# A change to a kernel

A Trainium2 kernel in Tile for eight cores. Each change is traced through the code before it is run; then its result is given, and at the end why.

## The inputs

From the reference program:

~~~python
kernel_name = 'mk_prb_d1_jaxref_r4_d640e3'
~~~

The reference program's inputs, by name, type and shape, before any split over the cores:

~~~text
L0_attn_hidden_states: bfloat16 [16, 512, 256]
L0_attn_up_w: bfloat16 [512, 256]
L0_attn_gate_w: bfloat16 [512, 256]
L0_attn_conv_w: bfloat16 [512, 4]
L0_attn_conv_b: bfloat16 [512]
L0_attn_q_w: bfloat16 [64, 512]
L0_attn_k_w: bfloat16 [64, 512]
L0_attn_g_w: bfloat16 [64, 512]
L0_attn_g_b: bfloat16 [64]
L0_attn_tau_w: bfloat16 [64, 512]
L0_attn_tau_b: bfloat16 [64]
L0_attn_ig_w1: bfloat16 [16, 512]
L0_attn_ig_w2: bfloat16 [512, 16]
L0_attn_ig_b2: bfloat16 [512]
L0_attn_residual_weight: bfloat16 [512]
L0_attn_norm_weight: bfloat16 [512]
L0_attn_down_w: bfloat16 [256, 512]
L0_ffn_w1_w: bfloat16 [1024, 256]
L0_ffn_w1_s: bfloat16 [1024]
L0_ffn_w2_w: bfloat16 [1024, 256]
L0_ffn_w2_s: bfloat16 [1024]
L0_ffn_h1_w: bfloat16 [1024, 1024]
L0_ffn_h1_s: bfloat16 [1024]
L0_ffn_h2_w: bfloat16 [1024, 1024]
L0_ffn_h2_s: bfloat16 [1024]
L0_ffn_w3_w: bfloat16 [256, 1024]
L0_ffn_w3_s: bfloat16 [256]
~~~

## The kernel

This version passes the check below.

~~~python
import numpy as np
import ml_dtypes
from concourse import mybir
from concourse.bass import AP
BF = mybir.dt.bfloat16
F = mybir.dt.float32
U8 = mybir.dt.uint8
AF = mybir.ActivationFunctionType
OP = mybir.AluOpType
ALL8 = ("core_a", "core_b", "hbm")
def input_shard_spec():
    return {
        "L0_attn_hidden_states": (ALL8, None, None),
        "L0_ffn_w1_w": (ALL8, None),
        "L0_ffn_w2_w": (ALL8, None),
        "L0_ffn_h1_w": (ALL8, None),
        "L0_ffn_h2_w": (ALL8, None),
        "L0_ffn_w3_w": (None, ALL8),
    }
LEVELS_FINE = (16, 8, 4, 2, 1)
def _masks():
    m = np.zeros((128, 6, 32), np.uint8)
    j = np.arange(32)[:, None]
    i = np.arange(32)[None, :]
    for n, h in enumerate(LEVELS_FINE):
        ok = (j // (2 * h) == i // (2 * h)) & (j % (2 * h) < h) & (i % (2 * h) >= h)
        m[:, n, :] = np.tile(ok, (4, 1))
    m[:, 5, :] = np.tile(j == i, (4, 1))
    return m
def kernel(tc, ins, outs):
    nc = tc.nc
    V, G, S, T = nc.vector, nc.gpsimd, nc.scalar, nc.tensor
    A = lambda n: ins["L0_attn_" + n]
    W = lambda n: ins["L0_ffn_" + n]
    import contextlib
    with contextlib.ExitStack() as es:
        p = es.enter_context(tc.sbuf_pool(name="main", bufs=1))
        wk = es.enter_context(tc.sbuf_pool(name="work", bufs=2))
        pp = es.enter_context(tc.psum_pool(name="psum", bufs=1))
        def mm():
            return pp.tile([128, 512], F, tag="mm", bufs=6, name="mm")
        def tp(shape, dt):
            return pp.tile(shape, dt, tag="tp", bufs=2, name="tp")
        EN = mybir.EngineType
        es.enter_context(tc.manual_schedule(engines={EN.Activation, EN.DVE, EN.PE, EN.Pool, EN.SP}))
        ident = p.tile([128, 128], BF, name="ident")
        x_sb = p.tile([128, 8, 256], BF, name="x_sb")
        xv = A("hidden_states").rearrange("b (t p) d -> p b t d", p=128)
        w12 = p.tile([128, 2, 256], BF, name="w12")
        upw = p.tile([128, 4, 256], BF, name="upw", tag="sh0")
        h1w = p.tile([128, 1024], BF, name="h1w", tag="sh1")
        qkgt = p.tile([128, 2, 512], BF, name="qkgt", tag="sh2")
        gatew = p.tile([128, 4, 256], BF, name="gatew", tag="downT")
        ig1w = p.tile([16, 512], BF, name="ig1w")
        ig2w = p.tile([128, 4, 16], BF, name="ig2w")
        h2w = p.tile([128, 1024], BF, name="h2w", tag="sh4")
        w3w = p.tile([128, 2, 128], BF, name="w3w")
        downw = p.tile([128, 2, 512], BF, name="downw", tag="sh5")
        cwb = p.tile([128, 4, 4], BF, name="cwb")
        msk = p.tile([128, 6, 32], U8, name="msk")
        NA, NB = 22, 30
        vrowA = p.tile([NA, 128], BF, name="vrowA")
        vrowB = p.tile([NB, 128], BF, name="vrowB")
        off, vsrc = {}, {}
        for vrow, grp in ((vrowA, (("cb", A("conv_b"), 4), ("s1", W("w1_s"), 8), ("s2", W("w2_s"), 8), ("s3", W("w3_s"), 2))),
                          (vrowB, (("sh1", W("h1_s"), 8), ("sh2", W("h2_s"), 8), ("igb", A("ig_b2"), 4),
                                   ("rw", A("residual_weight"), 4), ("nw", A("norm_weight"), 4)))):
            r0 = 0
            for nm, src, n in grp:
                off[nm] = (vrow is vrowB, r0)
                vsrc[nm] = (vrow[r0:r0 + n, :], src.rearrange("(t p) -> t p", p=128))
                r0 += n
        for nm in ("g_b", "tau_b"):
            off[nm] = (True, r0)
            vsrc[nm] = (vrowB[r0:r0 + 1, :].rearrange("o (b k) -> o b k", b=2), A(nm).rearrange("(o b k) -> o b k", o=1, b=1).to_broadcast([1, 2, 64]))
            r0 += 1
        col = lambda nm, i=0: vecs[off[nm][0]][:, off[nm][1] + i:off[nm][1] + i + 1]
        Q, Q2 = nc.sync.dma_start, nc.scalar.dma_start
        Q3 = nc.gpsimd.dma_start
        Q(out=x_sb[:, 0:2, :], in_=xv[:, 0, 0:2])
        Q2(out=ident[:], in_=nc.inline_tensor(np.eye(128, dtype=ml_dtypes.bfloat16), name="identity_c")[:, :])
        Q(out=w12[:, 0], in_=W("w1_w")[:, :])
        Q2(out=w12[:, 1], in_=W("w2_w")[:, :])
        Q(out=x_sb[:, 2:4, :], in_=xv[:, 0, 2:4])
        Q(out=upw[:], in_=A("up_w").rearrange("(t p) i -> p t i", p=128))
        Q(out=x_sb[:, 4:8, :], in_=xv[:, 1])
        Q(out=h1w[:], in_=W("h1_w")[:, :])
        for k in ("s1", "s2", "cb", "s3"):
            Q3(out=vsrc[k][0], in_=vsrc[k][1])
        Q(out=cwb[:], in_=A("conv_w").rearrange("(t p) w -> p t w", p=128))
        for k in ("sh1", "sh2", "igb", "rw", "nw", "g_b", "tau_b"):
            Q(out=vsrc[k][0], in_=vsrc[k][1])
        Q(out=h2w[:], in_=W("h2_w")[:, :])
        Q(out=w3w[:], in_=W("w3_w").rearrange("(t p) c -> p t c", p=128))
        for n, nm in enumerate(("q_w", "k_w", "g_w", "tau_w")):
            Q(out=qkgt[64 * (n % 2):64 * (n % 2) + 64, n // 2, :], in_=A(nm)[:, :])
        Q(out=ig1w[:], in_=A("ig_w1")[:, :])
        Q(out=ig2w[:], in_=A("ig_w2").rearrange("(t p) r -> p t r", p=128))
        Q(out=gatew[:], in_=A("gate_w").rearrange("(t p) i -> p t i", p=128))
        Q(out=downw[:], in_=A("down_w").rearrange("(t p) d -> p t d", p=128))
        Q(out=msk[:], in_=nc.inline_tensor(_masks(), name="level_masks_c")[:, :, :])
        epsc = p.tile([128, 1], F, name="epsc")
        zeros = p.tile([128, 512], BF, name="zeros", tag="ksq")
        V.memset(zeros[:], 0.0)
        V.memset(epsc[:], 1e-5)
        S.preload_act_table_set("natural_log_exp_and_others")
        mhalf = p.tile([128, 8], F, name="mhalf")
        V.memset(mhalf[:], -0.5)
        lnc = p.tile([128, 1], F, name="lnc")
        V.memset(lnc[:], float(8 * np.log(2.0)))
        ones1 = p.tile([128, 2], BF, name="ones1")
        V.memset(ones1[:], 1.0)
        onesf = p.tile([128, 1], F, name="onesf")
        V.memset(onesf[:], 1.0)
        xT = p.tile([128, 4, 2, 516], BF, name="xT", tag="r2")
        V.memset(xT[:, :, :, 0:4], 0.0)
        ones_bd = p.tile([128, 128], BF, name="ones_bd")
        V.memset(ones_bd[:], 0.0)
        V.memset(ones_bd[0:64, 0:64], 1.0)
        V.memset(ones_bd[64:128, 64:128], 1.0)
        igA = p.tile([128, 4, 32], BF, name="igA")
        V.memset(igA[:], 0.0)
        igB = p.tile([128, 4, 4, 32], BF, name="igB")
        V.memset(igB[:], 0.0)
        fd = p.tile([128, 2, 4, 32], BF, name="fd")
        AT = p.tile([128, 2, 4, 512], BF, name="AT")
        G.memset(fd[:], 0.0)
        for b in range(2):
            base = AT[:, b, 0, 0:128]
            (ps_, pn_), (is_, in_) = base.ap
            G.memset(AP(base.tensor, base.offset, [(ps_, pn_), (640, 4), (is_, in_)]), 0.0)
        st = p.tile([128, 8, 6], F, name="st")
        mv = p.tile([128, 8, 2], F, name="mv")
        rstd = p.tile([128, 8], F, name="rstd")
        xn = p.tile([128, 8, 256], BF, name="xn", tag="sh8")
        xnT = p.tile([128, 2, 1024], BF, name="xnT")
        mA = p.tile([128, 4, 128], BF, name="mA")
        mB = p.tile([128, 8, 128], BF, name="mB", tag="sh6")
        mC = p.tile([128, 10, 128], BF, name="mC", tag="sh7")
        eA = p.tile([128, 8, 4, 128], BF, name="eA", tag="r1")
        eB = p.tile([128, 8, 8, 128], BF, name="eB", tag="r0")
        eC = p.tile([128, 8, 10, 128], BF, name="eC")
        shT = p.tile([128, 4, 2, 512], BF, name="shT")
        sg = p.tile([128, 4, 2, 512], BF, name="sg")
        hA = p.tile([128, 8, 1024], BF, name="hA")
        hB = p.tile([128, 8, 1024], BF, name="hB")
        vecs = [p.tile([128, NA], F, name="vecA"), p.tile([128, NB], F, name="vecB")]
        cw = p.tile([128, 4, 4], F, name="cw")
        gbh = p.tile([128, 5], F, name="gbh")
        def transposed(src, name, idx, eng):
            out = p.tile([128, 2, 512], BF, name=name)
            ps = tp([128, 2, 4, 128], BF)
            for a in range(2):
                for c in range(4):
                    T.transpose(ps[:, a, c, :], idx(src, a, c), ident[:])
            eng(out[:], ps[:].rearrange("p a c d -> p a (c d)"))
            return out
        def warm(n):
            ps = mm()
            for _ in range(n):
                T.matmul(ps[:], lhsT=zeros[:, 0:128], rhs=zeros[:], start=True, stop=True)
        def stat(*tiles):
            for t in tiles:
                V.bn_stats(st[:, t, :], x_sb[:, t, :])
            for t in tiles:
                V.bn_aggr(mv[:, t, :], st[:, t, :])
        def rstd_of(b):
            sl = slice(4 * b, 4 * b + 4)
            S.activation(rstd[:, sl], mv[:, sl, 1], AF.Ln, bias=epsc[:, 0:1])
            S.activation(rstd[:, sl], rstd[:, sl], AF.Exp, scale=-0.5)
        def vec_of(i, vrow, n):
            ps = tp([128, n], BF)
            T.transpose(ps[:], vrow[:], ident[0:n, 0:n])
            V.tensor_copy(vecs[i][:], ps[:])
        def normed(*tiles, E=V):
            for t in tiles:
                E.tensor_scalar(xn[:, t, :], x_sb[:, t, :], mv[:, t, 0:1], rstd[:, t:t + 1], op0=OP.subtract, op1=OP.mult)
        def xnT_of(b, e0, e1):
            for kt, e in ((0, e0), (1, e1)):
                ps = tp([128, 4, 128], BF)
                for t in range(4):
                    T.transpose(ps[:, t, :], xn[:, 4 * b + t, kt * 128:kt * 128 + 128], ident[:])
                e(xnT[:, kt, 512 * b:512 * b + 512], ps[:].rearrange("p t c -> p (t c)"))
        def up(t, b, ev):
            ps = mm()
            for kt in range(2):
                T.matmul(ps[:], lhsT=upT[:, kt, t * 128:t * 128 + 128], rhs=xnT[:, kt, b * 512:b * 512 + 512], start=kt == 0, stop=kt == 1)
            ev(xT[:, t, b, 4:516], ps[:])
        def gate(t, b):
            ps = mm()
            for kt in range(2):
                T.matmul(ps[:], lhsT=gateT[:, kt, t * 128:t * 128 + 128], rhs=xnT[:, kt, b * 512:b * 512 + 512], start=kt == 0, stop=kt == 1)
            th = p.tile([128, 512], F, name="th", tag=f"th{(t + b) % 2}")
            S.activation(th[:], ps[:], AF.Tanh, scale=0.5)
            V.scalar_tensor_tensor(sg[:, t, b, :], th[:], 1.0, ps[:], op0=OP.add, op1=OP.mult)
        cvs = {}
        def conv(t, E, b0=0, b1=2):
            if t not in cvs:
                cvs[t] = wk.tile([128, 2, 512], BF, name=f"c0_{t}", bufs=1)
            c0 = cvs[t][:, b0:b1]
            c1 = p.tile([128, b1 - b0, 512], BF, name="c1", tag="th0" if E is V else "th1")
            if E is G:
                E.tensor_scalar(c0, xT[:, t, b0:b1, 1:513], cw[:, t, 0:1], col("cb", t), op0=OP.mult, op1=OP.add)
            else:
                S.activation(c0, xT[:, t, b0:b1, 1:513], AF.Identity, bias=col("cb", t), scale=cw[:, t, 0:1])
            yield
            for j in range(1, 4):
                E.tensor_scalar(c1[:], xT[:, t, b0:b1, 1 + j:513 + j], cw[:, t, j:j + 1], 0.0, op0=OP.mult, op1=OP.add)
                yield
                E.tensor_tensor(c0, c0, c1[:], op=OP.add)
                yield
        def conv_silu(t):
            S.activation(shT[:, t], cvs[t][:], AF.Silu)
        def l1(b, m):
            pa, pb = mm(), mm()
            for w, ps in ((0, pa), (1, pb)):
                for kt in range(2):
                    T.matmul(ps[:], lhsT=eA[:, m, 2 * w + kt, :], rhs=xnT[:, kt, b * 512:b * 512 + 512], start=kt == 0, stop=kt == 1)
            sil = wk.tile([128, 512], BF, name="sil", bufs=3)
            S.activation(sil[:], pa[:], AF.Silu, scale=col("s1", m))
            V.scalar_tensor_tensor(hA[:, m, b * 512:b * 512 + 512], pb[:], col("s2", m), sil[:], op0=OP.mult, op1=OP.mult)
        def take(gen, n):
            for _ in range(n):
                if next(gen, 0) == 0:
                    return
        with tc.collective(replica_groups=[list(range(8))], shared_outs=[eA[:], eB[:], eC[:]], sems=3) as cc:
            def share(i, e, m):
                n = cc.remote_dma_broadcast_einops(e[:], m[:], remote_sem=cc.sems[i], repeat="R p f g -> S p R f g")
                cc.wait_inc(cc.sems[i], n, acquire=[e[:]])
            warm(6)
            ps = tp([128, 4, 128], BF)
            for n in range(4):
                T.transpose(ps[:, n, :], w12[:, n // 2, (n % 2) * 128:(n % 2) * 128 + 128], ident[:])
            S.copy(mA[:], ps[:])
            share(0, eA, mA)
            warm(2)
            stat(0, 1, 2, 3)
            rstd_of(0)
            normed(0, 1)
            normed(3, E=G)
            normed(2)
            stat(4, 5, 6)
            upT = transposed(upw, "upT", lambda s, a, c: s[:, c, a * 128:a * 128 + 128], S.copy)
            warm(2)
            pB = pp.tile([128, 8, 128], BF, tag="mm", bufs=6, name="mm")
            for n in range(8):
                T.transpose(pB[:, n, :], h1w[:, n * 128:n * 128 + 128], ident[:])
            xnT_of(0, S.copy, V.tensor_copy)
            warm(2)
            S.copy(mB[:], pB[:])
            stat(7)
            rstd_of(1)
            normed(4, 5, 6, 7)
            up(2, 0, S.copy)
            up(0, 0, S.copy)
            vec_of(0, vrowA, NA)
            V.tensor_copy(cw[:], cwb[:])
            up(1, 0, V.tensor_copy)
            up(3, 0, V.tensor_copy)
            S.preload_act_table_set("silu_and_others")
            xnT_of(1, V.tensor_copy, V.tensor_copy)
            l1(0, 0)
            l1(0, 1)
            cA, cB, cC = conv(2, G), conv(0, V), conv(1, V)
            up(2, 1, V.tensor_copy)
            up(0, 1, S.copy)
            share(1, eB, mB)
            take(cA, 2)
            l1(0, 2)
            take(cB, 1)
            up(1, 1, S.copy)
            up(3, 1, S.copy)
            take(cB, 2)
            l1(0, 3)
            take(cB, 1)
            take(cA, 2)
            for n in range(2):
                G.tensor_scalar(w3w[:, n, :], w3w[:, n, :], col("s3", n), None, op0=OP.mult)
            ps = tp([128, 8, 128], BF)
            for n in range(8):
                T.transpose(ps[:, n, :], h2w[:, n * 128:n * 128 + 128], ident[:])
            S.copy(mC[:, 0:8], ps[:])
            take(cA, 2)
            l1(0, 4)
            take(cB, 1)
            l1(0, 5)
            take(cB, 1)
            take(cC, 1)
            l1(0, 6)
            take(cB, 1)
            l1(0, 7)
            take(cC, 1)
            ps = tp([128, 2, 128], BF)
            for n in range(2):
                T.transpose(ps[:, n, :], w3w[:, n, :], ident[:])
            S.copy(mC[:, 8:10], ps[:])
            share(2, eC, mC)
            take(cA, 1)
        cD, cE = conv(3, G, 1, 2), conv(3, V, 0, 1)
        take(cD, 7)
        for m in range(8):
            l1(1, m)
            if m < 5:
                take(cC, 1)
            if m == 1:
                conv_silu(0)
            if m == 2:
                V.tensor_copy(igB[:, :, :, 0:16], ig2w[:].unsqueeze(2).to_broadcast([128, 4, 4, 16]))
            if m == 3:
                wT = transposed(qkgt, "wT", lambda s, a, c: s[:, a, c * 128:c * 128 + 128], S.copy)
            if m == 4:
                ps = tp([128, 4, 16], BF)
                for c_i in range(4):
                    T.transpose(ps[:, c_i, :], ig1w[:, c_i * 128:c_i * 128 + 128], ident[0:16, 0:16])
                S.copy(igA[:, :, 0:16], ps[:])
                take(cE, 1)
            if m in (5, 6):
                take(cE, 1)
            if m == 5:
                conv_silu(1)
            if m == 6:
                ig2T = p.tile([128, 512], BF, name="ig2T", tag="mA")
                ps = tp([128, 4, 128], BF)
                for c_i in range(4):
                    T.transpose(ps[:, c_i, :], igB[:, c_i].rearrange("p g r -> p (g r)"), ident[:])
                S.copy(ig2T[:], ps[:].rearrange("p c d -> p (c d)"))
                vec_of(1, vrowB, NB)
        take(cE, 4)
        V.tensor_scalar(gbh[:, 0:1], col("tau_b"), 0.5, None, op0=OP.mult)
        V.tensor_scalar(gbh[:, 1:5], vecs[1][:, off["igb"][1]:off["igb"][1] + 4], 0.5, None, op0=OP.mult)
        conv_silu(2)
        conv_silu(3)
        S.preload_act_table(AF.Gelu)
        hC = hA
        outb = p.tile([128, 8, 256], BF, name="outb", tag="sh8")
        acc = p.tile([128, 8, 256], F, name="acc")
        queue = []
        def hidden_group(src, dst, e, snm, m, t0, t1):
            def mms():
                ps = mm()
                for k in range(8):
                    T.matmul(ps[:, 0:t1 - t0], lhsT=e[:, m, k, :], rhs=src[:, k, t0:t1], start=k == 0, stop=k == 7)
                return ps
            return mms, lambda ps: S.activation(dst[:, m, t0:t1], ps[:, 0:t1 - t0], AF.Gelu, scale=col(snm, m))
        def final_group(tt):
            def mms():
                ps = mm()
                for k in range(8):
                    T.matmul(ps[:, 0:256], lhsT=hC[:, k, tt * 128:tt * 128 + 128], rhs=eC[:, k, 8:10, :].rearrange("p a c -> p (a c)"), start=k == 0, stop=k == 7)
                return ps
            return mms, lambda ps: V.tensor_add(outb[:, tt, :], ps[:, 0:256], acc[:, tt, :])
        gath = [p.tile([128, 8, n, 256], BF, name=f"gath{i}", tag=f"r{i}") for i, n in enumerate((4, 2, 2))]
        ov = outs[0].rearrange("(r b) (t p) d -> p r b t d", p=128, b=2)
        ccs = []
        def send(i, dst, t0, t1):
            if not ccs:
                ccs.append(es.enter_context(tc.collective(replica_groups=[list(range(8))], shared_outs=[g_[:] for g_ in gath], sems=4)))
            cc = ccs[0]
            n = cc.remote_dma_broadcast_einops(dst, outb[:, t0:t1, :], remote_sem=cc.sems[i], repeat="R p f g -> S p R f g")
            cc.wait_inc(cc.sems[i], n, acquire=[dst])
            for tt in range(t0, t1):
                nc.sync.dma_start(out=ov[:, :, tt // 4, tt % 4, :], in_=dst[:, :, tt - t0, :])
        def sender(group, *a):
            mms, ev = group
            def ev2(ps):
                ev(ps)
                send(*a)
            return mms, ev2
        def h1g(b, m):
            return hidden_group(hA, hB, eB, "sh1", m, 512 * b, 512 * b + 512)
        def h2g(m, t0, t1):
            return hidden_group(hB, hC, eC, "sh2", m, t0, t1)
        queue += [h1g(0, m) for m in range(8)] + [h1g(1, m) for m in range(4)] + [h2g(m, 0, 512) for m in range(8)]
        queue += [final_group(0), final_group(1), final_group(2), sender(final_group(3), 0, gath[0][:], 0, 4)]
        queue += [h1g(1, m) for m in range(4, 8)] + [h2g(m, 512, 768) for m in range(8)] + [h2g(0, 768, 1024)]
        queue += [final_group(4), sender(final_group(5), 1, gath[1][:], 4, 6)]
        queue += [h2g(m, 768, 1024) for m in range(1, 8)]
        queue += [sender(final_group(6), 2, gath[2][:, :, 0:1, :], 6, 7), sender(final_group(7), 3, gath[2][:, :, 1:2, :], 7, 8)]
        held = []
        def ffn(n=1, hold=False):
            for _ in range(min(n, len(queue))):
                mms, ev = queue.pop(0)
                ps = mms()
                held.append((ev, ps))
                if not hold:
                    release()
        def release():
            while held:
                ev, ps = held.pop(0)
                ev(ps)
        vtok = p.tile([128, 8, 512], BF, name="vtok")
        vT = p.tile([128, 4, 2, 512], BF, name="vT", tag="vx")
        zs = []
        def z_of(b):
            ps = tp([128, 512], F)
            for g_ in range(4):
                T.matmul(ps[32 * g_:32 * g_ + 32, :], lhsT=igA[:, g_, :], rhs=xT[:, g_, b, 4:516], start=True, stop=True, tile_position=(0, 32 * g_))
            z = wk.tile([128, 512], BF, name="z")
            V.tensor_copy(z[:], ps[:])
            zs.append(z)
        def value(t):
            for b in range(2):
                ps = mm()
                T.matmul(ps[:], lhsT=ig2T[:, t * 128:t * 128 + 128], rhs=zs[b][:], start=True, stop=True)
                th = p.tile([128, 512], F, name="th", tag=f"th{(t + b) % 2}")
                S.activation(th[:], ps[:], AF.Tanh, bias=gbh[:, 1 + t:2 + t], scale=0.5)
                V.scalar_tensor_tensor(vT[:, t, b, :], th[:], 1.0, xT[:, t, b, 4:516], op0=OP.add, op1=OP.mult)
        def vtok_of(b, tt):
            ps = tp([128, 2, 4, 128], BF)
            for d in range(2):
                for t in range(4):
                    T.transpose(ps[:, d, t, :], vT[:, t, b, (tt + d) * 128:(tt + d) * 128 + 128], ident[:])
            S.copy(vtok[:, 4 * b + tt:4 * b + tt + 2, :], ps[:].rearrange("p d t c -> p d (t c)"))
        tau = p.tile([128, 512], F, name="tau", tag="sh0")
        u = p.tile([128, 512], F, name="u", tag="sh1")
        g = p.tile([128, 512], F, name="g", tag="sh3")
        lg = p.tile([128, 512], F, name="lg", tag="sh6")
        gt = p.tile([128, 512], F, name="gt", tag="sh4")
        c = p.tile([128, 512], F, name="c", tag="sh2")
        kf = p.tile([128, 512], F, name="kf", tag="sh7")
        nn = p.tile([128, 512], F, name="nn")
        ksq = p.tile([128, 512], BF, name="ksq", tag="ksq")
        qs = p.tile([128, 512], BF, name="qs")
        kn = p.tile([128, 512], BF, name="kn")
        def proj(n):
            ps = mm()
            for kt in (0, 1, 3, 2):
                for b in range(2):
                    T.matmul(ps[64 * b:64 * b + 64, :], lhsT=wT[:, n // 2, kt * 128 + (n % 2) * 64:kt * 128 + (n % 2) * 64 + 64],
                             rhs=shT[:, kt, b, :], start=kt == 0, stop=kt == 2)
            return ps
        ffn(2, hold=True)
        pk = proj(1)
        pt = proj(3)
        release()
        V.tensor_copy(kf[:], pk[:])
        S.square(ksq[:], pk[:])
        S.activation(tau[:], pt[:], AF.Tanh, bias=gbh[:, 0:1], scale=0.5)
        S.preload_act_table(AF.Softplus)
        pg = proj(2)
        S.activation(g[:], pg[:], AF.Softplus, bias=col("g_b"))
        S.preload_act_table_set("natural_log_exp_and_others")
        pn = tp([128, 512], F)
        T.matmul(pn[:], lhsT=ones_bd[:], rhs=ksq[:], start=True, stop=True)
        pq = proj(0)
        V.tensor_scalar(tau[:], tau[:], 0.5, 0.5, op0=OP.mult, op1=OP.add)
        V.tensor_scalar(nn[:], pn[:], 1e-24, None, op0=OP.max)
        z_of(0)
        V.tensor_scalar(qs[:], pq[:], 0.5 * 64 ** -0.5, None, op0=OP.mult)
        V.tensor_mul(gt[:], g[:], tau[:])
        V.tensor_tensor_scan(c[:], onesf[:].to_broadcast([128, 512]), gt[:], 0.0, op0=OP.mult, op1=OP.add)
        V.tensor_scalar(lg[:], g[:], 2.0 ** -63, None, op0=OP.max)
        nref = p.tile([128, 3], F, name="nref")
        cr = c[:].rearrange("p (n w) -> p n w", w=128)
        V.tensor_scalar(nref[:], cr[:, 0:3, 127], -1.0, None, op0=OP.mult)
        V.tensor_scalar(u[:], pg[:], col("g_b"), None, op0=OP.add)
        S.activation(nn[:], nn[:], AF.Ln, scale=65536.0)
        S.activation(lg[:], lg[:], AF.Ln)
        ffn(6, hold=True)
        V.tensor_tensor(lg[:], lg[:], u[:], op=OP.min)
        V.tensor_mul(lg[:], lg[:], tau[:])
        V.scalar_tensor_tensor(lg[:], nn[:], -0.5, lg[:], op0=OP.mult, op1=OP.add)
        FINE = (64, 32, 16, 8, 4, 2, 1)
        X = {}
        xt_ = p.tile([128, 2, 512], BF, name="x_big")
        X[256], X[128] = xt_[:, 0], xt_[:, 1]
        dd, dpair, xpair = {}, {}, {}
        for i in range(0, 7, 2):
            n = min(2, 7 - i)
            dt_ = wk.tile([128, n, 512], mybir.dt.float16, name=f"d{i}", tag=f"c0_{i // 2}", bufs=1)
            xt_ = p.tile([128, n, 512], BF, name=f"x{i}", **({"tag": ("upT", None, "gateT", None, "wT")[i]} if i < 6 else {}))
            for k in range(n):
                dd[FINE[i + k]], X[FINE[i + k]] = dt_[:, k], xt_[:, k]
            dpair[i], xpair[i] = dt_, xt_
        def split(a, h):
            return a.rearrange("p (n two h) -> p n two h", two=2, h=h)
        def diff(h, E):
            cv, dv = split(c[:], h), split(dd[h], h)
            ref = cv[:, :, 0, h - 1:h].to_broadcast([128, 256 // h, h])
            E.tensor_tensor(dv[:, :, 0, :], cv[:, :, 0, :], ref, op=OP.subtract)
            E.tensor_tensor(dv[:, :, 1, :], ref, cv[:, :, 1, :], op=OP.subtract)
        for h in (16, 8, 4, 2, 1):
            diff(h, G)
        for h in (64, 32):
            diff(h, V)
        pos = lambda h, n, r: (X[h][:, 2 * h * n:2 * h * n + h], X[h][:, 2 * h * n + h:2 * h * n + 2 * h], nref[:, r:r + 1], cr[:, r, 127:128])
        for h, n, r in ((256, 0, 1), (128, 0, 0), (128, 1, 2)):
            k_, q_, nr, rf = pos(h, n, r)
            o = 2 * h * n
            S.activation(k_, c[:, o:o + h], AF.Exp, bias=nr)
            S.activation(q_, c[:, o + h:o + 2 * h], AF.Exp, bias=rf, scale=-1.0)
        S.activation(lg[:], lg[:], AF.Exp, bias=lnc[:, 0:1])
        V.tensor_mul(kn[:], kf[:], lg[:])
        S.activation(xpair[2][:], dpair[2][:], AF.Exp)
        S.activation(xpair[0][:], dpair[0][:], AF.Exp)
        S.activation(xpair[4][:], dpair[4][:], AF.Exp)
        S.activation(xpair[6][:], dpair[6][:], AF.Exp)
        S.preload_act_table(AF.Gelu)
        def scale_x(h):
            xv_ = split(X[h], h)
            V.tensor_mul(xv_[:, :, 0, :], xv_[:, :, 0, :], split(kn[:], h)[:, :, 0, :])
            V.tensor_mul(xv_[:, :, 1, :], xv_[:, :, 1, :], split(qs[:], h)[:, :, 1, :])
        def lv():
            return [mm() for _ in range(2)]
        def score256():
            ps = lv()
            x_ = X[256]
            for J in range(2):
                for b in range(2):
                    T.matmul(ps[b][:, J * 256:J * 256 + 256], lhsT=x_[64 * b:64 * b + 64, J * 128:J * 128 + 128], rhs=x_[64 * b:64 * b + 64, 256:512], start=True, stop=True)
            for b in range(2):
                V.tensor_copy(AT[:, b, 0:2, 256:512], ps[b][:].rearrange("p (j i) -> p j i", j=2))
        def score128():
            ps = lv()
            x_ = X[128]
            for n in range(2):
                for b in range(2):
                    T.matmul(ps[b][:, n * 128:n * 128 + 128], lhsT=x_[64 * b:64 * b + 64, n * 256:n * 256 + 128],
                             rhs=x_[64 * b:64 * b + 64, n * 256 + 128:n * 256 + 256], start=True, stop=True)
            for b in range(2):
                base = AT[:, b, 0, 128:256]
                (ps_, pn_), (is_, in_) = base.ap
                V.tensor_copy(AP(base.tensor, base.offset, [(ps_, pn_), (1280, 2), (is_, in_)]), ps[b][:, 0:256].rearrange("p (j i) -> p j i", j=2))
        def dview(p0, p1, c0, w, b):
            base = AT[p0:p1, b, 0, c0:c0 + w]
            (ps_, pn_), (is_, in_) = base.ap
            return AP(base.tensor, base.offset, [(ps_, pn_), (640, 4), (is_, in_)])
        def fine(ps, o, L, R):
            for n in range(16):
                for b in range(2):
                    sl = slice(64 * b, 64 * b + 64)
                    po = 32 * (n % 4)
                    T.matmul(ps[b][po:po + 32, o + (n // 4) * 32:o + (n // 4) * 32 + 32], lhsT=L[sl, n * 32:n * 32 + 32],
                             rhs=R[sl, n * 32:n * 32 + 32], start=True, stop=True, tile_position=(64 * b, po))
        def fine_out(ps, o, n):
            for b in range(2):
                V.copy_predicated(fd[:, b], msk[:, n:n + 1, :].to_broadcast([128, 4, 32]),
                                  ps[b][:, o:o + 128].rearrange("p (j i) -> p j i", j=4))
        def score_mid():
            ps = lv()
            for n in range(4):
                for b in range(2):
                    sl = slice(64 * b, 64 * b + 64)
                    T.matmul(ps[b][0:64, n * 64:n * 64 + 64], lhsT=X[64][sl, n * 128:n * 128 + 64], rhs=X[64][sl, n * 128 + 64:n * 128 + 128], start=True, stop=True)
            for n in range(8):
                for b in range(2):
                    sl = slice(64 * b, 64 * b + 64)
                    po = 64 * (n % 2)
                    T.matmul(ps[b][po:po + 32, 256 + (n // 2) * 32:256 + (n // 2) * 32 + 32], lhsT=X[32][sl, n * 64:n * 64 + 32],
                             rhs=X[32][sl, n * 64 + 32:n * 64 + 64], start=True, stop=True, tile_position=(64 * b, po))
            fine(ps, 384, X[16], X[16])
            for b in range(2):
                V.tensor_copy(dview(0, 64, 64, 64, b), ps[b][0:64, 0:256].rearrange("p (j i) -> p j i", j=4))
                for gq in range(2):
                    V.tensor_copy(dview(64 * gq, 64 * gq + 32, 64 * gq + 32, 32, b), ps[b][64 * gq:64 * gq + 32, 256:384].rearrange("p (j i) -> p j i", j=4))
            fine_out(ps, 384, 0)
        def score_fine():
            ps = lv()
            for n, h in enumerate((8, 4, 2, 1)):
                fine(ps, 128 * n, X[h], X[h])
            for n in range(4):
                fine_out(ps, 128 * n, n + 1)
        def score_diag():
            ps = lv()
            fine(ps, 0, kn, qs)
            fine_out(ps, 0, 5)
            for gq in range(4):
                for b in range(2):
                    V.tensor_copy(dview(32 * gq, 32 * gq + 32, 32 * gq, 32, b), fd[32 * gq:32 * gq + 32, b])
        xg = p.tile([128, 4, 2, 512], BF, name="xg", tag="vx")
        rms = p.tile([128, 8], F, name="rms")
        downT = p.tile([128, 4, 256], BF, name="downT")
        xsqs = {}
        def down_weights():
            ps = tp([128, 4, 2, 128], BF)
            for c_i in range(4):
                for hh in range(2):
                    T.transpose(ps[:, c_i, hh, :], downw[:, hh, c_i * 128:c_i * 128 + 128], ident[:])
            for c_i in range(4):
                V.tensor_scalar(downT[:, c_i, :], ps[:, c_i].rearrange("p h d -> p (h d)"), col("nw", c_i), None, op0=OP.mult)
        def attend(b, t):
            ps = mm()
            for J in range(4):
                T.matmul(ps[:, J * 128:512], lhsT=vtok[:, 4 * b + J, t * 128:t * 128 + 128], rhs=AT[:, b, J, J * 128:512], start=J == 0, stop=J == 3)
            og = wk.tile([128, 512], BF, name="og")
            V.scalar_tensor_tensor(og[:], shT[:, t, b, :], col("rw", t), ps[:], op0=OP.mult, op1=OP.add)
            V.tensor_mul(xg[:, t, b, :], og[:], sg[:, t, b, :])
            xsqs[b, t] = wk.tile([128, 512], BF, name=f"xsq{t}", bufs=1)
            V.tensor_mul(xsqs[b, t][:], xg[:, t, b, :], xg[:, t, b, :])
        def rms_of(b):
            ps = tp([128, 4], F)
            for tt in range(4):
                for t in range(4):
                    T.matmul(ps[:, tt:tt + 1], lhsT=xsqs[b, t][:, tt * 128:tt * 128 + 128], rhs=ones1[:, 0:1], start=t == 0, stop=t == 3)
            sl = slice(4 * b, 4 * b + 4)
            V.tensor_scalar(rms[:, sl], ps[:], 1.0 / 512, 4e-5, op0=OP.mult, op1=OP.add)
            G.tensor_tensor(rms[:, sl], rms[:, sl], mhalf[:, 0:4], op=OP.pow)
        def down(b, tt):
            ps = tp([128, 256], F)
            for t in range(4):
                T.matmul(ps[:], lhsT=xg[:, t, b, tt * 128:tt * 128 + 128], rhs=downT[:, t, :], start=t == 0, stop=t == 3)
            i = 4 * b + tt
            V.scalar_tensor_tensor(acc[:, i, :], ps[:], rms[:, i:i + 1], x_sb[:, i, :], op0=OP.mult, op1=OP.add)
        scale_x(256)
        scale_x(128)
        release()
        z_of(1)
        ffn()
        score256()
        for h in (64, 32, 16):
            scale_x(h)
        ffn()
        score128()
        value(0)
        ffn()
        score_mid()
        value(1)
        ffn()
        for h in (8, 4, 2, 1):
            scale_x(h)
        value(2)
        ffn()
        score_fine()
        value(3)
        gateT = transposed(gatew, "gateT", lambda s, a, c: s[:, c, a * 128:a * 128 + 128], S.copy)
        ffn()
        score_diag()
        gate(0, 0)
        vtok_of(0, 0)
        vtok_of(0, 2)
        ffn()
        gate(1, 0)
        vtok_of(1, 0)
        vtok_of(1, 2)
        ffn()
        attend(0, 0)
        gate(2, 0)
        ffn()
        attend(0, 1)
        gate(3, 0)
        down_weights()
        ffn()
        attend(0, 2)
        attend(0, 3)
        ffn()
        gate(0, 1)
        rms_of(0)
        while len(queue) > 28:
            ffn()
        for tt in range(4):
            down(0, tt)
        ffn(2)
        for t in range(4):
            attend(1, t)
            if t < 3:
                gate(t + 1, 1)
            ffn()
        ffn()
        rms_of(1)
        ffn()
        for tt in range(4):
            down(1, tt)
            ffn()
        ffn(99)
~~~

## The check

Each version is built for the chip and then run in the instruction-level simulator with its race detector on. The run must end, and the outputs must be finite and agree with the reference within bounds. A version can fail by a data race, a semaphore race, a deadlock, NaN or inf, wrong values, a read of memory that it has not written, or a refusal by the build. The simulator fills memory that was never written with NaN and refuses most reads of bytes that still belong to an earlier tile. Tile gives a tile its slot at its first write; tiles of one tag take their slots in the order in which the code first writes them, while other ready work may be reordered; a deadlock over slots is found when the kernel is built. The race detector takes semaphore waits and drains, with what follows from them, as order. Queue order serves between TensorE's matmuls and transposes, except in the row-tile case below; on another engine it does not order a compute instruction's write after an earlier compute instruction's read, whatever the distance. It also counts as data races, when nothing orders them, two engines on one PSUM bank and 32-partition quadrant, reads included; two matmuls from different row tiles of one tiling mode into one bank and quadrant; and two Pool instructions in which different Q7 cores both read or both write the same 16 partitions, the cores being counted from each operand's start partition. A wait on an engine's compute instruction covers its earlier compute instructions. Most reads of SBUF or PSUM bytes last written under another tensor's name are refused, padding included.

## Change 1, to the kernel above

~~~diff
--- before.py
+++ after.py
@@ -2,6 +2,7 @@
 import ml_dtypes
 from concourse import mybir
 from concourse.bass import AP
+from concourse.libnrt import PhysicalAddress, get_dma_mask_from_physical, logical_to_physical_core_id
 BF = mybir.dt.bfloat16
 F = mybir.dt.float32
 U8 = mybir.dt.uint8
@@ -356,8 +357,16 @@
             if not ccs:
                 ccs.append(es.enter_context(tc.collective(replica_groups=[list(range(8))], shared_outs=[g_[:] for g_ in gath], sems=4)))
             cc = ccs[0]
-            n = cc.remote_dma_broadcast_einops(dst, outb[:, t0:t1, :], remote_sem=cc.sems[i], repeat="R p f g -> S p R f g")
-            cc.wait_inc(cc.sems[i], n, acquire=[dst])
+            for arm in tc.SwitchCoreId([EN.Pool], n=128):
+                rank = arm.logical % 8
+                root = logical_to_physical_core_id(arm.logical - rank, arm.node_id_4)
+                pa = PhysicalAddress.from_phys(root)
+                mask = get_dma_mask_from_physical(arm.pa.phys, root)
+                two = [e for e in range(16) if mask >> e & 1][:2]
+                cc.remote_dma(dst[:, rank], outb[:, t0:t1, :], remote_sem=cc.sems[i], pid=pa.pnc, routing_id=pa.rid,
+                              dma_engine_mask=sum(1 << e for e in two))
+                if rank == 0:
+                    cc.wait_inc(cc.sems[i], 16, acquire=[dst])
             for tt in range(t0, t1):
                 nc.sync.dma_start(out=ov[:, :, tt // 4, tt % 4, :], in_=dst[:, :, tt - t0, :])
         def sender(group, *a):
~~~

### Trace

1. The diff, hunk by hunk.
- Import hunk: brings in `PhysicalAddress`, `get_dma_mask_from_physical` and `logical_to_physical_core_id`. It touches no buffer.
- `send` hunk: removes `remote_dma_broadcast_einops(dst, outb[:, t0:t1, :], ...)` and the unconditional `cc.wait_inc(cc.sems[i], n, acquire=[dst])`. It adds a switch on core id on Pool. Each arm issues one `cc.remote_dma` into `dst[:, rank]` of a root core over two DMA engines. Only the arm with `rank == 0` contains `cc.wait_inc(cc.sems[i], 16, acquire=[dst])`.
- Touched: `gath0` (tag `r0`), `gath1` (tag `r1`), `gath2` (tag `r2`), four semaphores, and `outb` as source. The `nc.sync.dma_start` loop after it stays outside the switch.

2. Shapes. `gath` has n = 4, 2, 2, so `gath0` is [128, 8, 4, 256]. For send 0, `dst[:, rank]` is [128, 4, 256] and `outb[:, 0:4, :]` is [128, 4, 256]. For send 1, both sides are [128, 2, 256]. For sends 2 and 3, `dst` is `gath[2][:, :, 0:1, :]` and then `1:2`, so both sides are [128, 1, 256]. Indices stay inside: `rank = arm.logical % 8` lies in 0..7, and dimension 1 of `dst` has 8 entries. Both sides are SBUF and BF, so nothing is cast. The shapes agree.

3. Destination core. For logical 0, rank is 0 and the root is the physical id of logical 0. For logical 3, rank is 3 and the root is again logical 0. For logical 7, rank is 7 with the same root. With `replica_groups=[list(range(8))]` the other arms up to 127 are for other placements, and each group of eight still has one root. So on a run of eight cores the only gather buffers that receive data are those on rank 0. Ranks 1 to 7 receive nothing.

4. Does the count of 16 match on the root? `two` takes the first two set bits of the mask. If each participating engine posts +1, each sender contributes 2, and 8 senders contribute 16. The Trainium skill's page on DMA says that the semaphore counts engines that finish independently, each posting after its own data lands. It also says that for an ordinary SWDGE copy all 16 engines post, and for HWDGE the sequencer adds the remainder. How this helper increments under a mask is not printed. The two-engine choice and the constant 16 fit 8 × 2, which makes 16 the full count. Each send uses its own `cc.sems[i]`, i = 0..3, so increments of different sends do not share a wait. On that reading the root's wait covers all eight slices, but the helper itself remains unseen.

5. The removed wait. Before, every core executed `cc.wait_inc(..., acquire=[dst])`, and every core's `dst` held eight slices broadcast by its peers. Now cores of rank 1..7 have no wait and no acquire. Does a missing wait there leave an incoming write unordered against the output DMA? By step 3 nothing arrives in those cores' gather buffers, so there is no such write to race with. The fault to look for on those cores is in the read itself.

6. The read on ranks 1..7. The code after the switch is
`for tt in range(t0, t1): nc.sync.dma_start(out=ov[:, :, tt // 4, tt % 4, :], in_=dst[:, :, tt - t0, :])`.
There is no rank guard, so all eight cores issue it. For send 0 it runs at tt = 0, 1, 2, 3, and each trip reads `dst[:, :, tt, :]`, that is 8 × 256 elements on each of 128 partitions. Who wrote those bytes under the name `gath0` on rank 1? The candidates are the remote DMA (which goes to the root), a memset of `gath` (none in the code) and a local copy into rank 1's own slice (none, since even its own contribution goes to the root). Nobody wrote them.

7. What lies in those bytes. `gath0` has tag `r0`, and its earlier tenant is `eB`: `eB = p.tile([128, 8, 8, 128], BF, name="eB", tag="r0")`. That is 8·8·128·2 = 16384 bytes per partition. `gath0` is 8·4·256·2 = 16384 bytes as well, exactly the same span. `eB` was filled on every core by `share(1, eB, mB)`. So on rank 1 the output DMA of send 0 reads bytes last written as `eB`, under a new name. The check refuses that. `gath1` is 8·2·256·2 = 8192 bytes, over `eA` in `r1` (8·4·128·2 = 8192). `gath2` is 8192 bytes over `xT` in `r2`, whose 4·2·516·2 = 8256 bytes were written by `up` and by the memset. Sends 1 to 3 meet the same condition.

8. Could the opening of the second collective with `shared_outs=[g_[:] for g_ in gath]` count as a write? It declares the buffers as targets for peers and claims their slots. No printed line stores data into them, and a claim does not put values there. If the old bytes were treated as cleared instead, the read would be of memory that was never written, the same class of failure. If neither were refused, `ov` on ranks 1..7 would receive weights of `eB`, which are wrong values.

9. Could an output taken only from rank 0 save it? On rank 0 the wait of 16 precedes the reads, and all eight slices are present. That would make the values right there. The refused reads on the other seven cores still take place in the run, and `ov` covers all ranks' rows on every core.

10. Neighbours on the engines. Beside the sends, the Pool work left at that point is the `pow` of `rms_of(1)`, on `rms`, which touches neither `outb` nor `gath`. Source tiles of `outb` are written by `final_group` on the vector engine before `send` in the code, and each range t0..t1 is sent once, so no rewrite of `outb` follows. Whether the builder joins the switch's wait to the later sync DMAs on the root is not visible in the printed lines.

11. Forecast. The fault certain on every schedule is the unguarded output DMA on ranks 1..7, reading `gath0` whose bytes still belong to `eB`. Uncertain extras are the helper's increment under the mask and the switch's builder rules. The first failure expected is a refused read of stale or unwritten memory at send 0 on a non-root core.

Verdict before the run: it reads memory that it has not written, or goes out of bounds (chance of passing: 13 in 100).

### Result

The version read memory that it had not written, or went out of bounds.

~~~text
concourse.bass_interp.WorkerFailure: Worker process crashed during simulation: 2 (exit code 1), 3 (exit code 1), 4 (exit code 1), 5 (exit code 1), 6 (exit code 1), 8 (exit code 1)
Worker 2 raised RuntimeError: Attempt to read data for sbuf tensor gath0_581 (id: 83) accessed memory that's potentially conflicting with
- eB_189 (line 142, id: 43)
(The other workers' errors are in this exception's `raised`, and on stderr.)
~~~

## Trying a fix

Steps 6 and 7 found this. Worker 2 names gath0_581 (id: 83) over eB_189 (line 142, id: 43), the r0 pair of step 7. The repair tried here keeps the output read on the root, the only core whose gath is filled; SP must then enter the switch.

~~~diff
--- before.py
+++ after.py
@@ -358,5 +358,5 @@
                 ccs.append(es.enter_context(tc.collective(replica_groups=[list(range(8))], shared_outs=[g_[:] for g_ in gath], sems=4)))
             cc = ccs[0]
-            for arm in tc.SwitchCoreId([EN.Pool], n=128):
+            for arm in tc.SwitchCoreId([EN.Pool, EN.SP], n=128):
                 rank = arm.logical % 8
                 root = logical_to_physical_core_id(arm.logical - rank, arm.node_id_4)
@@ -368,6 +368,6 @@
                 if rank == 0:
                     cc.wait_inc(cc.sems[i], 16, acquire=[dst])
-            for tt in range(t0, t1):
-                nc.sync.dma_start(out=ov[:, :, tt // 4, tt % 4, :], in_=dst[:, :, tt - t0, :])
+                    for tt in range(t0, t1):
+                        nc.sync.dma_start(out=ov[:, :, tt // 4, tt % 4, :], in_=dst[:, :, tt - t0, :])
         def sender(group, *a):
             mms, ev = group
~~~

Only a root arm now reads gath, and a read inside that arm waits for its 16 counts, so no core reads the old eB bytes. Two risks remain. The other seven cores leave their output unwritten, which fails if the check compares every core. The switch also now spans Pool and SP with DMAs in the arm, which the builder may refuse. Together these weigh about as much as the cure. Chance of passing: 50 in 100.

The patched version passed the check.

The pass confirms that the guarded read removes the refused one; the patched version was not run on a chip. The patch cures the fault and keeps the gather to one root, but gives up the output of the other seven cores, which the check accepted unwritten. "SP must then enter the switch" is not proven, since no run tested the guarded loop without `EN.SP` in the switch. All four sends share the mended loop, so no other place needs the guard.

## Why change 1 failed

By the check's rule on most reads, a buffer may be read only where something filled it under its own name. A count does not supply data: a dependent after the join waits for the largest count over the arms, and the join pads the others up to it. The earlier broadcast filled all slices on every core, which protected the loop. After the change only the root's `gath` tiles are filled, but the loop after the switch has no rank guard, so the other seven cores read theirs as well. On a chip the seven cores would store the bytes of the earlier tiles as output, those of `eB` in send 0 (not run).

The trace in hindsight. The forecast was right, and by the right cause. Steps 3, 6 and 7 decided it.

Step 5 is false in "cores of rank 1..7 have no wait and no acquire": a dependent after the join waits for the largest count over the arms, 16, and the join pads those cores up to it. Its "every core executed `cc.wait_inc(..., acquire=[dst])`" is wrong too: by default the call executes nothing and only declares a count, and the core's later reads of `dst` are what wait for it. Its conclusion stands.

Step 4 rested on an unseen increment rule; the patched version keeps two engines and 16 and passes, which supports 8 × 2 = 16. Step 10 left open whether the root's DMAs wait after the join; they do, for the largest count over the arms. In the patched version they stand inside the arm and wait for that arm's count. Step 8's alternatives are not run: the message confirms the conflict with the earlier tile.

To carry over. When a broadcast to all cores becomes a gather to one root, list every later read of the receive buffer and check that it runs only on a core where something filled the bytes it reads. A wait satisfied by padding at a join does not prove that data arrived.
